# A change to a kernel

A Trainium2 kernel in raw Bass. Each change is traced through the code before it is run; then its result is given, and at the end why.

## The inputs

From the reference program:

~~~python
kernel_name = 'mk_adj_resnorm_d2_adj_r2_9432c3'
~~~

The reference program's inputs, by name, type and shape:

~~~text
x: float32 [5120, 64]
adj: float32 [5120, 5120]
L0_gnn_W_u: float32 [64, 64]
L0_gnn_diag_u: float32 [2048]
L0_gnn_par_u: float32 [2]
L0_gnn_W_i: float32 [64, 64]
L0_gnn_diag_i: float32 [3072]
L0_gnn_par_i: float32 [2]
L0_gnn_ln_gamma: float32 [64]
L0_gnn_ln_beta: float32 [64]
L1_gnn_W: float32 [64, 64]
L1_gnn_b: float32 [64]
~~~

## The kernel

This version passes the check below. Lines that stand in the diff are not repeated here, as marked.

~~~python
import concourse.bass as bass
from concourse import mybir
from contextlib import ExitStack
N = 5120
F = 64
P = 128
NB = N // P
JW = 512
JB = JW // P
NJ = N // JW
CB = 4
NQ = NB // CB
GB = 8
NG = NB // GB
RES = 2
# ... lines 16 to 35 stand in the diff
    x_rows = x.rearrange("(b p) f -> p b f", p=P)
    out_rows = out.rearrange("(b p) f -> p b f", p=P)
    adj_rows = adj.rearrange("(b p) j -> p b j", p=P)
    ctx = ExitStack()
    with ctx:
        def sb(name, shape, dt=f32):
            return ctx.enter_context(nc.sbuf_tensor(name, shape, dt))
# ... lines 43 to 91 stand in the diff
        consts_loaded = sem("consts_loaded")
        weights_loaded = sem("weights_loaded")
        slot_loaded = [sem(f"slot_loaded{i}") for i in range(NS)]
        spare_loaded = [sem(f"spare_loaded{i}") for i in range(SPARE)]
# ... lines 96 to 103 stand in the diff
        pool_chain = sem("pool_chain")
        weights_zeroed = sem("weights_zeroed")
        ident_ready = sem("ident_ready")
        fold_ready = sem("fold_ready")
        zeros_ready = sem("zeros_ready")
        ones_ready = sem("ones_ready")
        diagT_done = sem("diagT_done")
        xT_done = sem("xT_done")
        xT_ready = sem("xT_ready")
        xw_done = sem("xw_done")
        e_ready = sem("e_ready")
        z_ready = sem("z_ready")
        residual_ready = sem("residual_ready")
        t_done = sem("t_done")
# ... lines 118 to 125 stand in the diff
        h_read = sem("h_read")
        h_squared = sem("h_squared")
        h_rstd_ready = sem("h_rstd_ready")
        var_ready = sem("var_ready")
        root_ready = sem("root_ready")
        normed = sem("normed")
        x1_ready = sem("x1_ready")
        dinv_sum = sem("dinv_sum")
        dinv_root = sem("dinv_root")
        acc_done = sem("acc_done")
        oT_ready = sem("oT_ready")
        o_turned = sem("o_turned")
        o_read = sem("o_read")
        o_centred = sem("o_centred")
        o_squared = sem("o_squared")
        o_var = sem("o_var")
        o_root = sem("o_root")
        out_ready = sem("out_ready")
        dve_chain = sem("dve_chain")
        finish_chain = sem("finish_chain")
        def feat(v, n=GB):
            return v[:, :].unsqueeze(1).to_broadcast([P, n, F])
        def rows(v, n=GB, f=F):
            return v.unsqueeze(2).to_broadcast([P, n, f])
        def chunk(step, q):
            return slot[(step * NQ + q) % NS]
# ... lines 152 to 159 stand in the diff
                for m in range(RES * NQ)]
        block = ctx.enter_context(nc.Block())
        @block.sync
        def _(sp):
            def load(view, landed, q, J):
                sp.dma_start(view, adj_rows[:, q * CB:(q + 1) * CB, J * JW:(J + 1) * JW]).then_inc(landed, 16)
            for c in range(NJ * NQ):
                if c >= NS:
                    n = c - NS
                    if n % NQ == NQ - 1:
                        sp.wait_ge(t_done, n // NQ + 1)
                    else:
                        sp.wait_ge(chunk_summed, n // NQ * (NQ - 1) + n % NQ + 1)
                    sp.wait_ge(chunk_cut, c - NS + 1)
                load(slot[c % NS][:, :, :], slot_loaded[c % NS], c % NQ, (c // NQ + RES) % NJ)
# ... lines 175 to 183 stand in the diff
                    if k == 1 and q == NQ - 1:
                        sp.wait_ge(acc_done, s + 1)
                    elif k == 1:
                        sp.wait_ge(chunk_swept, m + 1)
                    else:
                        sp.wait_ge(chunk_swept, RES * (NQ - 1) + (k - 2) * RES * NQ + m + 1)
                    sp.dma_start(pair[m], adj_rows[:, m * WB:(m + 1) * WB, k * RES * JW:(k + 1) * RES * JW])\
                      .then_inc(resident(s, q)[1], 16)
        @block.gpsimd
        def _(pool):
            chain = [0]
            def link(ins):
                chain[0] += 1
                ins.then_inc(pool_chain, 1)
                pool.wait_ge(pool_chain, chain[0])
# ... lines 199 to 205 stand in the diff
            nc.gpsimd.memset(zeros[:, :], 0.0).then_inc(zeros_ready, 1)
            link(nc.gpsimd.memset(fold[:, :], 0.0))
            link(put(fold[:, :], 1.0, [[-1, F]], 0))
            put(fold[:, :], 1.0, [[-1, F]], -F).then_inc(fold_ready, 1)
            link(nc.gpsimd.memset(fold_t[:, :], 0.0))
            link(nc.gpsimd.memset(fold_t[:, F - 1:F], -1.0))
            for h in range(2):
                link(put(fold_t[:, 0:F - 1], 1.0, [[-1, F - 1]], -h * F))
                link(put(fold_t[:, F - 1:F], 0.0, [[0, 1]], -(h * F + F - 1)))
                put(fold_t[:, F:F + 1], 1.0, [[0, 1]], -(h * F + F - 1)).then_inc(fold_ready, 1)
                pool.wait_ge(fold_ready, 2 + h)
            pool.wait_ge(consts_loaded, 16 * 7)
            for g in range(NG):
                pool.wait_ge(e_ready, g + 1)
                Xg = X[:, g * GB:(g + 1) * GB, :]
                link(nc.gpsimd.tensor_scalar(Xg, Xg, 2.0, None, ALU.mult))
# ... lines 222 to 234 stand in the diff
                Yg = Y[g % 2][:, :, :]
                pool.wait_ge(h_read, g + 1)
                nc.gpsimd.tensor_tensor(SQ[:, :, :], Yg, Yg, ALU.mult).then_inc(h_squared, 1)
                pool.wait_ge(h_rstd_ready, g + 1)
                link(nc.gpsimd.tensor_tensor(Yg, Yg, rows(h_rstd[g % 2][:, :]), ALU.mult))
                link(nc.gpsimd.tensor_tensor(Yg, Yg, feat(gamma_b), ALU.mult))
                if g == 0:
                    pool.wait_ge(residual_ready, NG)
                nc.gpsimd.tensor_tensor(Yg, Yg, X[:, g * GB:(g + 1) * GB, :], ALU.add).then_inc(normed, 1)
            for g in range(NG):
                norm_h(g)
        @block.scalar
        def _(act):
            for g in range(NG):
                act.dma_start(X[:, g * GB:(g + 1) * GB, :], x_rows[:, g * GB:(g + 1) * GB, :])\
                   .then_inc(x_loaded[g], 16)
                if g == 0:
                    act.dma_start(diag[0:USERS, :], diag_u.rearrange("(b p) -> b p", p=P)).then_inc(consts_loaded, 16)
# ... lines 253 to 301 stand in the diff
            copy_xT(NG + 3)
            copy_xT(NG + 4)
            def copy_oT(J):
                if J < RES:
                    act.wait_ge(acc_done, J + 1)
                    act.wait_ge(h_turned, NG)
                else:
                    act.wait_ge(chunk_swept, RES * (NQ - 1) + J // RES * RES * NQ)
                    act.wait_ge(o_turned, J - RES + 1)
                nc.scalar.activation(turn[J % RES][:, :], bank[J % 4][:, :], ACT.Copy).then_inc(oT_ready, 1)
            def finish(J):
                par_ = J % RES
                act.wait_ge(o_centred, J + 1)
                nc.scalar.activation(Y[0][:, JB:2 * JB, :], Y[0][:, 0:JB, :], ACT.Square).then_inc(o_squared, 1)
                act.wait_ge(o_var, J + 1)
                nc.scalar.activation(std[:, 0:JB], var[:, 0:JB], ACT.Sqrt).then_inc(o_root, 1)
                act.wait_ge(out_ready, J + 1)
                act.dma_start(out_rows[:, J * JB:(J + 1) * JB, :], Y[1][:, par_ * JB:(par_ + 1) * JB, :])\
                   .then_inc(out_stored[par_], 16)
            for k in range(NJ // RES):
                for s in range(RES):
                    copy_oT(k * RES + s)
                for s in range(RES):
                    finish(k * RES + s)
            for i in range(2):
                act.wait_ge(out_stored[i], 16 * (NJ // 2))
        @block.vector
        def _(dve):
            chain = [0]
            def link(ins):
                chain[0] += 1
                ins.then_inc(dve_chain, 1)
                dve.wait_ge(dve_chain, chain[0])
            v = nc.vector
            dve.wait_ge(consts_loaded, 16 * 7)
            link(v.tensor_tensor(par2[:, 0:1], par[:, 0:1], par[:, 1:2], ALU.mult))
            link(v.tensor_tensor(par2[:, 1:2], par[:, 2:3], par[:, 3:4], ALU.mult))
            dve.wait_ge(diagT_done, 1)
            link(v.tensor_scalar(scale[:, 0:USERS], bank[5][:, 0:USERS], par2[:, 0:1], None, ALU.mult))
            link(v.tensor_scalar(scale[:, USERS:NB], bank[5][:, USERS:NB], par2[:, 1:2], None, ALU.mult))
            for g in range(NG):
                b0, b1_ = g * GB, (g + 1) * GB
                dve.wait_ge(xw_done, g + 1)
                link(v.tensor_tensor(C[:, :, :], xw_ps, rows(scale[:, b0:b1_]), ALU.mult))
                link(v.tensor_tensor(C[:, :, :], C[:, :, :], X[:, b0:b1_, :], ALU.add))
                link(v.tensor_reduce(rsum[:, :], C[:, :, :], AX, ALU.add))
                v.scalar_tensor_tensor(E[:, b0:b1_, 0:F - 1], rows(rsum[:, :], GB, F - 1), -1.0 / F,
                                       C[:, :, 0:F - 1], ALU.mult, ALU.add).then_inc(e_ready, 1)
            def copy_tT(step):
                dve.wait_ge(t_done, step + 1)
# ... lines 352 to 394 stand in the diff
            link(v.tensor_scalar(mask[:, 0:late], deg[:, NB - late:NB], 1.0, None, ALU.add))
            v.tensor_scalar(dinv[:, :], mask[:, :], 1.2e-38, None, ALU.max).then_inc(dinv_sum, 1)
            dve.wait_ge(dinv_root, 1)
            link(v.tensor_scalar(mask[:, :], mask[:, :], 0.0, None, ALU.is_gt))
            link(v.reciprocal(dinv[:, :], dinv[:, :]))
            link(v.tensor_tensor(dinv[:, :], dinv[:, :], mask[:, :], ALU.mult))
            def inverse_std(n, dst):
                v.tensor_scalar(var[:, :], rsum[:, :], 1.0 / F, EPS, ALU.mult, ALU.add).then_inc(var_ready, 1)
                dve.wait_ge(root_ready, n + 1)
                return v.reciprocal(dst, std[:, :])
            def stats_h(g, n):
                dve.wait_ge(h_turned, g + 1)
                v.tensor_copy(Y[g % 2][:, :, :], h_turn).then_inc(h_read, 1)
                if g == NG - 1:
                    make_z(0)
                dve.wait_ge(h_squared, g + 1)
                link(v.tensor_reduce(rsum[:, :], SQ[:, :, :], AX, ALU.add))
                inverse_std(n, h_rstd[g % 2][:, :]).then_inc(h_rstd_ready, 1)
            def norm_y(g, n):
                dve.wait_ge(normed, g + 1)
                Yg = Y[g % 2][:, :, :]
                link(v.tensor_reduce(rsum[:, :], Yg, AX, ALU.add))
                link(v.scalar_tensor_tensor(C[:, :, :], rows(rsum[:, :]), -1.0 / F, Yg, ALU.mult, ALU.add))
                link(v.tensor_tensor(Yg, C[:, :, :], C[:, :, :], ALU.mult))
                link(v.tensor_reduce(rsum[:, :], Yg, AX, ALU.add))
                link(inverse_std(n, rstd[:, :]))
                v.tensor_tensor(X[:, g * GB:(g + 1) * GB, :], C[:, :, :], rows(rstd[:, :]), ALU.mult)\
                 .then_inc(x1_ready, 1)
            def make_z(g):
                dve.wait_ge(xw_done, NG + g + 1)
                v.tensor_tensor(E[:, g * GB:(g + 1) * GB, :], xw_ps, rows(dinv[:, g * GB:(g + 1) * GB]),
                                ALU.mult).then_inc(z_ready, 1)
            for n, (what, g) in enumerate(NORMS):
                if what == "h":
                    stats_h(g, n)
                else:
                    norm_y(g, n)
                if (what, g) == ("y", NG - 2):
                    make_z(1)
            for g in range(2, NG):
                make_z(g)
            def finish(J):
                i = J % RES
                o, sq, r = Y[0][:, 0:JB, :], Y[0][:, JB:2 * JB, :], rstd[:, 0:JB]
                stage = Y[1][:, i * JB:(i + 1) * JB, :]
                blocks = slice(J * JB, (J + 1) * JB)
                def after(n, ins):
                    ins.then_inc(finish_chain, 1)
                    dve.wait_ge(finish_chain, J * 6 + n)
                dve.wait_ge(o_turned, J + 1)
                if J >= 1:
                    dve.wait_ge(out_ready, J)
                v.tensor_tensor(o, o_turn[i], E[:, blocks, :], ALU.add).then_inc(o_read, 1)
                dve.wait_ge(o_read, J + 1)
                after(1, v.tensor_tensor(o, o, rows(dinv[:, blocks], JB), ALU.mult))
                after(2, v.tensor_tensor(o, o, feat(bias_b, JB), ALU.add))
                after(3, v.scalar_tensor_tensor(o, o, 0.0, X[:, blocks, :], ALU.max, ALU.add))
                after(4, v.tensor_reduce(rsum[:, 0:JB], o, AX, ALU.add))
                v.scalar_tensor_tensor(o, rows(rsum[:, 0:JB], JB), -1.0 / F, o, ALU.mult, ALU.add)\
                 .then_inc(o_centred, 1)
                dve.wait_ge(o_squared, J + 1)
                after(5, v.tensor_reduce(rsum[:, 0:JB], sq, AX, ALU.add))
                v.tensor_scalar(var[:, 0:JB], rsum[:, 0:JB], 1.0 / F, EPS, ALU.mult, ALU.add).then_inc(o_var, 1)
                dve.wait_ge(o_root, J + 1)
                after(6, v.reciprocal(r, std[:, 0:JB]))
                if J >= RES:
                    dve.wait_ge(out_stored[i], J // RES * 16)
                v.tensor_tensor(stage, o, rows(r, JB), ALU.mult).then_inc(out_ready, 1)
            for J in range(NJ):
                finish(J)
        @block.tensor
        def _(pe):
            mm = nc.tensor.matmul
            pe.wait_ge(ident_ready, 1)
            pe.wait_ge(consts_loaded, 16 * 7)
            nc.tensor.transpose(bank[5][:, 0:NB], diag[:, :], ident[0:NB, 0:NB]).then_inc(diagT_done, 1)
            pe.wait_ge(weights_loaded, 16 * 6)
            def transpose_rows(g):
                for i in range(GB // 2):
                    b = g * GB + 2 * i
                    last = nc.tensor.transpose(xT_ps[:, i * P:(i + 1) * P],
                                               X[:, b:b + 2, :].rearrange("p b f -> p (b f)"), ident[:, :])
                last.then_inc(xT_done, 1)
# ... lines 478 to 484 stand in the diff
                return mm(acc[half[b % 2], :], E[:, b, :], view[:, b % CB, :], start=(b < 2), stop=(b >= NB - 2))
            def project_x(g):
                pe.wait_ge(x_loaded[g], 16)
                if g >= 1:
                    pe.wait_ge(xT_ready, g)
                transpose_rows(g)
                if g >= 1:
                    pe.wait_ge(e_ready, g)
                project(g, 0 if g * GB < USERS else 1)
            project_x(0)
            project_x(1)
            pe.wait_ge(zeros_ready, 1)
            for _ in range(WARM):
                for g in range(NG):
                    mm(bank[g][:, :], zeros[:, 0:P], zeros[:, :], start=True, stop=True)
            for g in range(NG):
                if g + 1 < NG and g > 0:
                    project_x(g + 1)
                if g == 0:
# ... lines 504 to 512 stand in the diff
                pe.wait_ge(tT_ready, step + 1)
                for jb in range(JB):
# ... lines 515 to 529 stand in the diff
                    pe.wait_ge(h_read, g)
                for k in range(CB):
# ... lines 532 to 590 stand in the diff
                transpose_rows(g)
            def project_x1(g):
                if g >= 1:
                    pe.wait_ge(z_ready, g)
                project(NG + g, 2)
            def out_sweep(s, q):
                view, landed, loads = resident(s, q)
                pe.wait_ge(landed, loads * 16)
                for b in range(q * CB, (q + 1) * CB):
                    last = sweep(bank[s], view, b)
                last.then_inc(chunk_swept if q < NQ - 1 else acc_done, 1)
            def pair_sweep(k, m):
                landed, loads = resident(m % RES, m // RES)[1:]
                pe.wait_ge(landed, (loads + k) * 16)
                for s in range(RES):
                    for b in range(m * WB, (m + 1) * WB):
                        last = mm(bank[(k * RES + s) % 4][half[b % 2], :], E[:, b, :],
                                  pair[m][:, b % WB, s * JW:(s + 1) * JW], start=(b < 2), stop=(b >= NB - 2))
                last.then_inc(chunk_swept, 1)
            def turn_o(J):
                pe.wait_ge(oT_ready, J + 1)
                if J == 0:
                    pe.wait_ge(h_read, NG)
                if J >= RES:
                    pe.wait_ge(o_read, J - RES + 1)
                for jb in range(JB):
                    last = mm(o_turn[J % RES][:, jb, :], turn[J % RES][:, jb * P:(jb + 1) * P], fold[:, :],
                              start=True, stop=True)
                last.then_inc(o_turned, 1)
            def first_round(lo, hi):
                for q in range(lo, hi):
                    pe.wait_ge(z_ready, q * CB // GB + 1)
                    for s in range(RES):
                        out_sweep(s, q)
            transpose_x1(0)
            turn_h(NG - 1)
            project_x1(0)
            transpose_x1(1)
            project_x1(1)
            transpose_x1(2)
            first_round(0, 2)
            project_x1(2)
            transpose_x1(3)
            first_round(2, 4)
            project_x1(3)
            first_round(4, 7)
            transpose_x1(4)
            first_round(7, 8)
            project_x1(4)
            first_round(8, NQ)
            for k in range(1, NJ // RES):
                if k >= 2:
                    pe.wait_ge(oT_ready, (k - 1) * RES)
                for m in range(RES * NQ):
                    pair_sweep(k, m)
                    if m == 1:
                        for s in range(RES):
                            turn_o((k - 1) * RES + s)
            for s in range(RES):
                turn_o(NJ - RES + s)
_INS = ['x', 'adj', 'L0_gnn_W_u', 'L0_gnn_diag_u', 'L0_gnn_par_u', 'L0_gnn_W_i', 'L0_gnn_diag_i',
        'L0_gnn_par_i', 'L0_gnn_ln_gamma', 'L0_gnn_ln_beta', 'L1_gnn_W', 'L1_gnn_b']
def kernel(**inputs):
    import numpy as _np
    import concourse.bacc as _bacc
    from concourse import mybir as _mybir
    from concourse.bass_utils import run_bass_kernel_spmd as _run
    nc = _bacc.Bacc("TRN2", target_bir_lowering=False, num_devices=1)
    arrays, args = {}, []
    for name in _INS:
        a = _np.ascontiguousarray(inputs[name])
        arrays[f"in_{name}_dram"] = a
        args.append(nc.dram_tensor(f"in_{name}_dram", a.shape, _mybir.dt.from_np(a.dtype), kind="ExternalInput").ap())
    args.append(nc.dram_tensor("out_dram", (N, F), _mybir.dt.float32, kind="ExternalOutput").ap())
    build(nc, *args)
    r = _run(nc, [arrays], core_ids=[0])
    return r.results[0]["out_dram"]
~~~

## The check

Each version is built for the chip and then run in the instruction-level simulator with its race detector on. The run must end, and the outputs must be finite and agree with the reference within bounds. A version can fail by a data race, a semaphore race, a deadlock, NaN or inf, wrong values, a read of memory that it has not written, or a refusal by the build. The simulator fills memory that was never written with NaN and refuses most reads of bytes that still belong to an earlier tile.

## Change 1, to the kernel above

~~~diff
--- before.py
+++ after.py
@@ -16,20 +16,20 @@
 USERS = 2048 // P
 HS = NG * JB
 Q32 = 32
-NS = 13
-NU = NG * (NJ - 1)
+NS = 9
+UNITS = 2
+UQ = 4
 SPARE = NB // CB * RES - NS
-T_UNITS = 4
-ACT_MOVES = [(1, 0), (2, 1), (3, 2), (0, 3), (2, 0), (1, 3), (3, 1)]
-DVE_MOVES = [(0, 0), (1, 1), (2, 2), (3, 3)]
-POOL_MOVES = [(0, 1), (1, 2), (2, 3), (3, 0), (0, 2)]
+T_GROUPS = 7
+ACT_MOVES = [(a, c) for a in range(4) for c in range(4) if (a + c) % 2]
+POOL_MOVES = [(a, c) for a in range(4) for c in range(4) if (a + c) % 2 == 0]
+ACT_COPIES = [(a, d) for a in range(4) for d in range(1, 4) if (a + d) % 2]
+DVE_COPIES = [(a, d) for a in range(4) for d in range(1, 4) if (a + d) % 2 == 0]
 EPS = 1e-5
 NORMS = [("h", 0)] + [v for g in range(1, NG) for v in (("h", g), ("y", g - 1))] + [("y", NG - 1)]
-ROOT_AFTER = [9, 12, 14, 16, 18, 19]
-WARM = 4
+WARM = 1
 def build(nc, x, adj, W_u, diag_u, par_u, W_i, diag_i, par_i, gamma, beta, W1, b1, out):
     f32 = mybir.dt.float32
-    bf16 = mybir.dt.bfloat16
     ALU = mybir.AluOpType
     ACT = mybir.ActivationFunctionType
     AX = mybir.AxisListType.X
@@ -43,49 +43,52 @@
         def sem(name):
             return ctx.enter_context(nc.semaphore(name))
         slot = [sb(f"slot{i}", [P, CB, JW]) for i in range(NS)]
-        cut = [sb(f"cut{i}", [P, 4, 2, JW]) for i in range(2)]
-        turned = [sb(f"turned{i}", [P, 4, 2, JW]) for i in range(2)]
+        cut = [sb(f"cut{i}", [P, 4, 2, 2, JW]) for i in range(UNITS)]
+        cut_last = sb("cut_last", [P, 4, 2, JW])
+        turned = sb("turned", [P, 4, 2, JW])
         WB = CB // RES
         X = sb("X", [P, NB, F])
         E = sb("E", [P, NB, F])
-        T = [sb(f"T{i}", [P, JB, F + 1]) for i in range(2)]
-        spare_of = [v[:, :, :, :].rearrange("p c h j -> p (c h j)") for v in (*cut, *turned)]
-        spare = [spare_of[i // 2][:, i % 2 * CB * JW:(i % 2 + 1) * CB * JW].rearrange("p (b j) -> p b j", b=CB)
-                 for i in range(SPARE)]
-        adjT = [spare_of[3][:, (2 + i) * 2 * JW:(3 + i) * 2 * JW].rearrange("p (e j) -> p e j", e=2)
-                for i in range(2)]
+        T = [sb(f"T{i}", [P, JB, 4, F]) for i in range(2)]
+        before = T[1][:, :, :, :].rearrange("p b d f -> p (b d f)")
+        after = T[0][:, :, :, :].rearrange("p b d f -> p (b d f)")
+        zeros = before[:, 0:512]
+        Wd = [before[:, 512:640], before[:, 640:768], sb("W_out", [P, P])[:, :]]
+        diag = before[0:NB, 768:768 + P]
+        Y = [after[:, i * GB * F:(i + 1) * GB * F].rearrange("p (b f) -> p b f", f=F) for i in range(2)]
+        spare_of = [(cut_last, "p c h j -> p (c h j)", 2), (cut[0], "p c h e j -> p (c h e j)", 4),
+                    (cut[1], "p c h e j -> p (c h e j)", 4), (turned, "p c h j -> p (c h j)", 2)]
+        spare = [v.rearrange(merge)[:, i * CB * JW:(i + 1) * CB * JW].rearrange("p (b j) -> p b j", b=CB)
+                 for v, merge, n in [(t[(slice(None),) * len(t.shape)], m, n) for t, m, n in spare_of] for i in range(n)]
         turn = [sb(f"turn{i}", [P, JW]) for i in range(2)]
         xT = turn[1][:, :]
-        Y = [sb(f"Y{i}", [P, GB, F]) for i in range(2)]
         C = sb("C", [P, GB, F])
         SQ = sb("SQ", [P, GB, F])
         ident = sb("ident", [P, P])
         fold = sb("fold", [P, F])
         fold_t = sb("fold_t", [P, F + 1])
-        zeros = sb("zeros", [P, 512], bf16)
-        Wd = sb("Wd", [P, 3, 2 * F])
         gamma_b = sb("gamma_b", [P, F])
         beta_b = sb("beta_b", [P, F])
         bias_b = sb("bias_b", [P, F])
         par = sb("par", [P, 4])
         par2 = sb("par2", [P, 2])
-        diag = sb("diag", [NB, P])
         scale = sb("scale", [P, NB])
         deg = sb("deg", [P, NB])
         dinv = sb("dinv", [P, NB])
-        mask = sb("mask", [P, NB])
+        mask = scale
         rsum = sb("rsum", [P, GB])
         var = sb("var", [P, GB])
         std = sb("std", [P, GB])
         rstd = sb("rstd", [P, GB])
         h_rstd = [sb(f"h_rstd{i}", [P, GB]) for i in range(2)]
-        bank = [ctx.enter_context(nc.psum_tensor(f"bank{i}", [P, 512], f32)) for i in range(8)]
+        acc = ctx.enter_context(nc.psum_tensor("acc", [P, 4, 512], f32))
+        bank = [acc[:, i, :] for i in range(4)]
+        bank += [ctx.enter_context(nc.psum_tensor(f"bank{i}", [P, 512], f32))[:, :] for i in range(4, 8)]
         half = [slice(0, F), slice(F, 2 * F)]
         t_acc = bank[5]
-        t_turn = bank[5][:, 0:JB * (F + 1)].rearrange("p (b f) -> p b f", f=F + 1)
+        t_turn = bank[6][:, 0:JB * (F + 1)].rearrange("p (b f) -> p b f", f=F + 1)
         h_turn = bank[5][:, :].rearrange("p (b f) -> p b f", f=F)
         o_turn = [bank[4 + i][:, 0:JB * F].rearrange("p (b f) -> p b f", f=F) for i in range(2)]
-        tr = [bank[6], bank[7]]
         xT_ps = bank[6]
         xw_ps = bank[7][:, :].rearrange("p (b f) -> p b f", f=F)
         x_loaded = [sem(f"x_loaded{g}") for g in range(NG)]
@@ -96,8 +99,8 @@
         chunk_summed = sem("chunk_summed")
         chunk_cut = sem("chunk_cut")
         moved_act = sem("moved_act")
-        moved_dve = sem("moved_dve")
         moved_pool = sem("moved_pool")
+        unit_used = sem("unit_used")
         turned_used = sem("turned_used")
         chunk_swept = sem("chunk_swept")
         out_stored = [sem(f"out_stored{i}") for i in range(2)]
@@ -118,8 +121,8 @@
         tT_ready = sem("tT_ready")
         t_turned = sem("t_turned")
         t_ready = sem("t_ready")
-        tr_done = sem("tr_done")
-        adjT_ready = [sem(f"adjT_ready{i}") for i in range(2)]
+        spread_act = sem("spread_act")
+        spread_dve = sem("spread_dve")
         h_done = sem("h_done")
         hT_ready = sem("hT_ready")
         h_turned = sem("h_turned")
@@ -152,8 +155,9 @@
         def loads_before(i):
             return len(range(i, NJ * NQ, NS))
         def resident(s, q):
-            if s == 0 and q < SPARE:
-                return spare[q], spare_loaded[q], 1
+            m = s * NQ + q
+            if m < SPARE:
+                return spare[m], spare_loaded[m], 1
             i = ((NJ - RES + s) * NQ + q) % NS
             return slot[i][:, :, :], slot_loaded[i], loads_before(i)
         pair = [resident(m % RES, m // RES)[0].rearrange("p b j -> p (b j)").rearrange("p (b j) -> p b j", b=WB)
@@ -175,9 +179,15 @@
                 if c == 0:
                     sp.wait_ge(weights_loaded, 16 * 6)
                     sp.wait_ge(consts_loaded, 16 * 7)
-            sp.wait_ge(turned_used, NU)
-            for q in range(SPARE):
-                load(spare[q], spare_loaded[q], q, 0)
+            for m in range(SPARE):
+                if m == 0:
+                    sp.wait_ge(moved_act, NJ * len(ACT_MOVES))
+                    sp.wait_ge(moved_pool, NJ * len(POOL_MOVES))
+                elif m in (2, 6):
+                    sp.wait_ge(h_done, 1 if m == 2 else 2)
+                elif m == 10:
+                    sp.wait_ge(h_done, 3)
+                load(spare[m], spare_loaded[m], m % NQ, m // NQ)
             for k in range(1, NJ // RES):
                 for m in range(RES * NQ):
                     s, q = m % RES, m // RES
@@ -199,7 +209,8 @@
             def put(v, value, pattern, base):
                 return nc.gpsimd.affine_select(out=v, in_=v, compare_op=ALU.not_equal, fill=value,
                                                base=base, pattern=pattern, channel_multiplier=1)
-            nc.gpsimd.memset(Wd[:, :, :], 0.0).then_inc(weights_zeroed, 1)
+            for w in Wd:
+                nc.gpsimd.memset(w, 0.0).then_inc(weights_zeroed, 1)
             link(nc.gpsimd.memset(ident[:, :], 0.0))
             put(ident[:, :], 1.0, [[-1, P]], 0).then_inc(ident_ready, 1)
             nc.gpsimd.memset(E[:, :, F - 1:F], 1.0).then_inc(ones_ready, 1)
@@ -222,13 +233,13 @@
                 nc.gpsimd.tensor_tensor(Xg, Xg, feat(beta_b), ALU.add).then_inc(residual_ready, 1)
             pool.wait_ge(residual_ready, NG)
             moves = 0
-            for u in range(NU):
-                pool.wait_ge(chunk_cut, 2 * u + 2)
-                if u >= 2:
-                    pool.wait_ge(turned_used, u - 1)
+            for step in range(NJ):
+                pool.wait_ge(chunk_cut, (step + 1) * NQ)
+                if step >= 1:
+                    pool.wait_ge(turned_used, step)
                 for a, c in POOL_MOVES:
-                    nc.gpsimd.tensor_copy(turned[u % 2][c * Q32:(c + 1) * Q32, a, :, :],
-                                          cut[u % 2][a * Q32:(a + 1) * Q32, c, :, :]).then_inc(moved_pool, 1)
+                    nc.gpsimd.tensor_copy(turned[c * Q32:(c + 1) * Q32, a, :, :],
+                                          cut_last[a * Q32:(a + 1) * Q32, c, :, :]).then_inc(moved_pool, 1)
                     moves += 1
                     pool.wait_ge(moved_pool, moves)
             def norm_h(g):
@@ -253,49 +264,61 @@
                     act.dma_start(diag[USERS:NB, :], diag_i.rearrange("(b p) -> b p", p=P)).then_inc(consts_loaded, 16)
                     act.dma_start(par[:, 0:2], par_u.unsqueeze(0).to_broadcast([P, 2])).then_inc(consts_loaded, 16)
                     act.dma_start(par[:, 2:4], par_i.unsqueeze(0).to_broadcast([P, 2])).then_inc(consts_loaded, 16)
-                    act.wait_ge(weights_zeroed, 1)
+                    act.wait_ge(weights_zeroed, 3)
                     for i, w in enumerate((W_u, W_i, W1)):
                         for r in range(2):
-                            act.dma_start(Wd[r * F:(r + 1) * F, i, r * F:(r + 1) * F], w)\
+                            act.dma_start(Wd[i][r * F:(r + 1) * F, r * F:(r + 1) * F], w)\
                                .then_inc(weights_loaded, 16)
             for v, d in ((gamma_b, gamma), (beta_b, beta), (bias_b, b1)):
                 act.dma_start(v[:, :], d.unsqueeze(0).to_broadcast([P, F])).then_inc(consts_loaded, 16)
             def copy_xT(n):
                 act.wait_ge(xT_done, n + 1)
                 nc.scalar.activation(xT, xT_ps[:, :], ACT.Copy).then_inc(xT_ready, 1)
-            def copy_adjT(e, n):
-                act.wait_ge(tr_done, n + 1)
-                nc.scalar.activation(adjT[n % 2][:, e, :], tr[e][:, :], ACT.Copy).then_inc(adjT_ready[e], 1)
+            def spread_T(step):
+                act.wait_ge(t_ready, 2 * step + 1)
+                for a, d in ACT_COPIES:
+                    c = (a + d) % 4
+                    nc.scalar.activation(T[step % 2][a * Q32:(a + 1) * Q32, :, d, :],
+                                         T[step % 2][c * Q32:(c + 1) * Q32, :, 0, :], ACT.Copy).then_inc(spread_act, 1)
+            def move(step):
+                act.wait_ge(chunk_cut, (step + 1) * NQ)
+                if step >= 1:
+                    act.wait_ge(turned_used, step)
+                for a, c in ACT_MOVES:
+                    nc.scalar.activation(turned[c * Q32:(c + 1) * Q32, a, :, :],
+                                         cut_last[a * Q32:(a + 1) * Q32, c, :, :], ACT.Copy).then_inc(moved_act, 1)
             for g in range(NG):
                 copy_xT(g)
-            for u in range(NU):
-                act.wait_ge(chunk_cut, 2 * u + 2)
-                if u >= 2:
-                    act.wait_ge(turned_used, u - 1)
-                for a, c in ACT_MOVES:
-                    nc.scalar.activation(turned[u % 2][c * Q32:(c + 1) * Q32, a, :, :],
-                                         cut[u % 2][a * Q32:(a + 1) * Q32, c, :, :], ACT.Copy).then_inc(moved_act, 1)
+            for step in range(NJ):
+                spread_T(step)
+                move(step)
             act.wait_ge(dinv_sum, 1)
             nc.scalar.activation(dinv[:, :], dinv[:, :], ACT.Sqrt).then_inc(dinv_root, 1)
             def root(n):
                 act.wait_ge(var_ready, n + 1)
                 nc.scalar.activation(std[:, :], var[:, :], ACT.Sqrt).then_inc(root_ready, 1)
             def copy_hT(g):
-                act.wait_ge(h_done, g + 1)
+                act.wait_ge(h_done, 2 if g < NG - 1 else 3)
                 if g >= 2:
                     act.wait_ge(h_turned, g - 1)
-                nc.scalar.activation(turn[g % 2][:, :].rearrange("p (k a r) -> p a k r", k=CB, r=Q32),
-                                     bank[g][:, :].rearrange("p (a k r) -> p a k r", k=CB, r=Q32),
+                if g < NG - 1:
+                    sums = acc[:, :, g * P:(g + 1) * P].rearrange("p a (k r) -> p a k r", r=Q32)
+                else:
+                    sums = bank[4].rearrange("p (a k r) -> p a k r", k=CB, r=Q32)
+                nc.scalar.activation(turn[g % 2][:, :].rearrange("p (k a r) -> p a k r", k=CB, r=Q32), sums,
                                      ACT.Copy).then_inc(hT_ready, 1)
-            for n in range(HS):
-                for e in range(2):
-                    copy_adjT(e, n)
-                if n % JB == 1 and n >= JB:
-                    copy_hT(n // JB - 1)
-                if n in ROOT_AFTER:
-                    root(ROOT_AFTER.index(n))
-            copy_hT(NG - 1)
-            for g, n in enumerate(range(len(ROOT_AFTER), len(NORMS))):
+            copy_hT(0)
+            copy_hT(1)
+            root(0)
+            root(1)
+            copy_hT(2)
+            root(2)
+            copy_hT(3)
+            root(3)
+            root(4)
+            copy_hT(4)
+            root(5)
+            for g, n in enumerate(range(6, len(NORMS))):
                 root(n)
                 if g < 3:
                     copy_xT(NG + g)
@@ -352,43 +375,40 @@
                 v.tensor_copy(turn[0][:, :], t_acc[:, :]).then_inc(tT_ready, 1)
             def copy_t(step, i):
                 dve.wait_ge(t_turned, step + 1)
-                v.tensor_copy(T[i][:, :, :], t_turn).then_inc(t_ready, 1)
+                v.tensor_copy(T[i][:, :, 0, :], t_turn[:, :, 0:F]).then_inc(t_ready, 1)
                 v.tensor_copy(deg[:, step * JB:(step + 1) * JB], t_turn[:, :, F]).then_inc(t_ready, 1)
+                dve.wait_ge(t_ready, 2 * step + 1)
+                for a, d in DVE_COPIES:
+                    c = (a + d) % 4
+                    v.tensor_copy(T[i][a * Q32:(a + 1) * Q32, :, d, :],
+                                  T[i][c * Q32:(c + 1) * Q32, :, 0, :]).then_inc(spread_dve, 1)
             def cut_chunk(c):
-                u, h = c // 2, c % 2
+                step, q = c // NQ, c % NQ
                 dve.wait_ge(slot_loaded[c % NS], (c // NS + 1) * 16)
-                if u >= 2 and h == 0:
-                    dve.wait_ge(moved_act, (u - 1) * len(ACT_MOVES))
-                    dve.wait_ge(moved_pool, (u - 1) * len(POOL_MOVES))
-                    dve.wait_ge(moved_dve, (u - 1) * len(DVE_MOVES))
-                v.transpose(cut[u % 2][:, :, h, :].rearrange("p c (j k r) -> p j k c r", j=JB, r=Q32),
+                if q < UNITS * UQ:
+                    u = q // UQ
+                    if step >= 1 and q % UQ == 0:
+                        dve.wait_ge(unit_used, (step - 1) * UNITS + u + 1)
+                    to = cut[u][:, :, q % 2, q % UQ // 2, :]
+                else:
+                    if step >= 1 and q == UNITS * UQ:
+                        dve.wait_ge(moved_act, step * len(ACT_MOVES))
+                        dve.wait_ge(moved_pool, step * len(POOL_MOVES))
+                    to = cut_last[:, :, q % 2, :]
+                v.transpose(to.rearrange("p c (j k r) -> p j k c r", j=JB, r=Q32),
                             slot[c % NS][:, :, :].rearrange("p k (j c r) -> p j k c r", j=JB, r=Q32))\
                  .then_inc(chunk_cut, 1)
-            def move(u):
-                dve.wait_ge(chunk_cut, 2 * u + 2)
-                if u >= 2:
-                    dve.wait_ge(turned_used, u - 1)
-                for a, c in DVE_MOVES:
-                    v.tensor_copy(turned[u % 2][c * Q32:(c + 1) * Q32, a, :, :],
-                                  cut[u % 2][a * Q32:(a + 1) * Q32, c, :, :]).then_inc(moved_dve, 1)
-            for c in range(4):
+            for c in range(NQ):
                 cut_chunk(c)
-            move(0)
             copy_tT(0)
             copy_t(0, 0)
-            for u in range(NU):
-                turn_due = u % NG == T_UNITS
-                step = u // NG + 1
-                if turn_due:
-                    copy_tT(step)
-                if u + 2 < NU:
-                    cut_chunk(2 * u + 4)
-                if turn_due:
-                    copy_t(step, step % 2)
-                if u + 2 < NU:
-                    cut_chunk(2 * u + 5)
-                if u + 1 < NU:
-                    move(u + 1)
+            for step in range(1, NJ):
+                for q in range(UQ):
+                    cut_chunk(step * NQ + q)
+                copy_tT(step)
+                copy_t(step, step % 2)
+                for q in range(UQ, NQ):
+                    cut_chunk(step * NQ + q)
             dve.wait_ge(t_ready, 2 * NJ)
             late = RES * JB
             link(v.tensor_scalar(mask[:, late:NB], deg[:, 0:NB - late], 1.0, None, ALU.add))
@@ -478,7 +498,7 @@
             def project(n, w):
                 pe.wait_ge(xT_ready, n + 1)
                 for i in range(GB // 2):
-                    last = mm(bank[7][:, i * P:(i + 1) * P], xT[:, i * P:(i + 1) * P], Wd[:, w, :],
+                    last = mm(bank[7][:, i * P:(i + 1) * P], xT[:, i * P:(i + 1) * P], Wd[w],
                               start=True, stop=True)
                 last.then_inc(xw_done, 1)
             def sweep(acc, view, b):
@@ -504,9 +524,9 @@
                     pe.wait_ge(ones_ready, 1)
                 pe.wait_ge(e_ready, g + 1)
                 for q in range(g * GB // CB, (g + 1) * GB // CB):
-                    pe.wait_ge(slot_loaded[q], 16)
+                    pe.wait_ge(slot_loaded[q % NS], (q // NS + 1) * 16)
                     for b in range(q * CB, (q + 1) * CB):
-                        last = sweep(t_acc, slot[q], b)
+                        last = sweep(t_acc, chunk(0, q), b)
                     last.then_inc(chunk_summed if q < NQ - 1 else t_done, 1)
             pe.wait_ge(fold_ready, 3)
             def turn_t(step):
@@ -515,15 +535,6 @@
                     last = mm(t_turn[:, jb, :], turn[0][:, jb * P:(jb + 1) * P], fold_t[:, :], start=True, stop=True)
                 last.then_inc(t_turned, 1)
             turn_t(0)
-            def transpose_adj(n):
-                gp, jb = n // JB, n % JB
-                for m in range(2 * CB):
-                    for e in range(2):
-                        last = nc.tensor.transpose(tr[e][:, :].rearrange("p (h a k r) -> p h k a r", h=2, k=CB, r=Q32)
-                                                   [:, m // CB, m % CB],
-                                                   chunk(NJ - 1, 2 * gp + m // CB)[half[e], m % CB, jb * P:(jb + 1) * P],
-                                                   ident[half[e], half[e]])
-                last.then_inc(tr_done, 1)
             def turn_h(g):
                 pe.wait_ge(hT_ready, g + 1)
                 if g >= 1:
@@ -532,59 +543,61 @@
                     last = nc.tensor.transpose(bank[5][:, :].rearrange("p (h k f) -> p k h f", h=2, f=F)[:, k],
                                                turn[g % 2][:, k * P:(k + 1) * P], ident[:, :])
                 last.then_inc(h_turned, 1)
+            def t_pairs(step, lo, hi):
+                for p in range(lo, hi):
+                    q = p // 2
+                    if p % 2 == 0:
+                        c = step * NQ + q
+                        pe.wait_ge(slot_loaded[c % NS], (c // NS + 1) * 16)
+                    for b in (2 * p, 2 * p + 1):
+                        last = sweep(t_acc, chunk(step, q), b)
+                    if p == HS - 1:
+                        last.then_inc(t_done, 1)
+                    elif p % 2 == 1:
+                        last.then_inc(chunk_summed, 1)
+            def h_group(step, u, jb):
+                for c in range(4):
+                    for a in range(4):
+                        rows_a = slice(a * Q32, (a + 1) * Q32)
+                        for h in range(2):
+                            last = mm(acc[half[h], a, u * 2 * P:(u + 1) * 2 * P], T[step % 2][rows_a, jb, (c - a) % 4, :],
+                                      cut[u][rows_a, c, h, :, jb * P:(jb + 1) * P],
+                                      start=False, stop=False, skip_group_check=True)
+                return last
+            def h_last(step, jb):
+                for h in range(2):
+                    last = mm(bank[4][half[h], :], T[step % 2][:, jb, 0, :], turned[:, :, h, jb * P:(jb + 1) * P],
+                              start=False, stop=False, skip_group_check=True)
+                return last
             def h_step(step):
-                pe.wait_ge(t_ready, step * 2 + 2)
-                for gp in range(NG):
-                    u = step * NG + gp
-                    if gp < T_UNITS:
-                        first, last_pair = gp * HS // T_UNITS, (gp + 1) * HS // T_UNITS
-                    else:
-                        first = last_pair = 0
-                    for jb in range(JB):
-                        for p in range(first + jb * (last_pair - first) // JB, first + (jb + 1) * (last_pair - first) // JB):
-                            q = p // 2
-                            if p % 2 == 0:
-                                c = (step + 1) * NQ + q
-                                pe.wait_ge(slot_loaded[c % NS], (c // NS + 1) * 16)
-                            for b in (2 * p, 2 * p + 1):
-                                last = sweep(t_acc, chunk(step + 1, q), b)
-                            if p == HS - 1:
-                                last.then_inc(t_done, 1)
-                            elif p % 2 == 1:
-                                last.then_inc(chunk_summed, 1)
-                        if gp == T_UNITS and jb == 1:
-                            turn_t(step + 1)
-                        if jb == 0:
-                            pe.wait_ge(moved_act, (u + 1) * len(ACT_MOVES))
-                            pe.wait_ge(moved_dve, (u + 1) * len(DVE_MOVES))
-                            pe.wait_ge(moved_pool, (u + 1) * len(POOL_MOVES))
-                        for h in range(2):
-                            last = mm(bank[gp][half[h], :], T[step % 2][:, jb, 0:F],
-                                      turned[u % 2][:, :, h, jb * P:(jb + 1) * P],
-                                      start=False, stop=False, skip_group_check=True)
-                    last.then_inc(turned_used, 1)
-            def last_h_step():
-                step = NJ - 1
-                transpose_adj(0)
-                pe.wait_ge(t_ready, step * 2 + 2)
-                for n in range(HS):
-                    gp, jb = n // JB, n % JB
-                    if n % JB == 2 and n >= JB:
-                        turn_h(gp - 1)
-                    for e in range(2):
-                        pe.wait_ge(adjT_ready[e], n + 1)
-                    if n + 1 < HS:
-                        transpose_adj(n + 1)
-                    for h in range(2):
-                        last = mm(bank[gp][half[h], :], T[step % 2][:, jb, 0:F],
-                                  adjT[n % 2][:, :, h * JW // 2:(h + 1) * JW // 2],
-                                  start=False, stop=False, skip_group_check=True)
+                final = step == NJ - 1
+                for n in range(UNITS * JB):
+                    u, jb = n // JB, n % JB
+                    if not final and n < T_GROUPS:
+                        t_pairs(step + 1, n * HS // T_GROUPS, (n + 1) * HS // T_GROUPS)
+                    if n == 0:
+                        pe.wait_ge(t_ready, step * 2 + 2)
+                        pe.wait_ge(spread_act, (step + 1) * len(ACT_COPIES))
+                        pe.wait_ge(spread_dve, (step + 1) * len(DVE_COPIES))
+                    if jb == 0:
+                        pe.wait_ge(chunk_cut, step * NQ + (u + 1) * UQ)
+                    last = h_group(step, u, jb)
                     if jb == JB - 1:
-                        last.then_inc(h_done, 1)
+                        last.then_inc(unit_used if not final else h_done, 1)
+                if not final:
+                    turn_t(step + 1)
+                pe.wait_ge(moved_act, (step + 1) * len(ACT_MOVES))
+                pe.wait_ge(moved_pool, (step + 1) * len(POOL_MOVES))
+                for jb in range(JB):
+                    if final and jb >= 2:
+                        turn_h(jb - 2)
+                    last = h_last(step, jb)
+                last.then_inc(turned_used if not final else h_done, 1)
             pe.wait_ge(xT_ready, NG)
-            for step in range(NJ - 1):
+            for step in range(NJ):
                 h_step(step)
-            last_h_step()
+            turn_h(2)
+            turn_h(3)
             def transpose_x1(g):
                 pe.wait_ge(x1_ready, g + 1)
                 pe.wait_ge(xT_ready, NG + g)
~~~

### Trace

1. Diff in order.
- Constants: NS 13→9, UNITS=2, UQ=4, SPARE=20-9=11, T_GROUPS=7. ACT_MOVES and POOL_MOVES hold 8 each; ACT_COPIES and DVE_COPIES hold 6 each. WARM is 1.
- Buffers: `cut` [P,4,2,2,JW] twice, `cut_last`, a single `turned`, and `T` [P,JB,4,F]. zeros, Wd[0:2] and diag alias T[1]; Y aliases T[0]; mask is scale. PSUM `acc` covers banks 0-3, and t_turn moves to bank 6.
- Semaphores: `unit_used`, `spread_act`, `spread_dve` are new; moved_dve, tr_done, adjT_ready go.
- SP spare loads, Pool/ACT moves, ACT spread and hT copies, DVE cuts, and PE h_step/h_group/h_last are rewritten.

2. Space. Old slots plus cut and turned: 13·8192+4·16384=172032. New: 9·8192+2·32768+2·16384=172032, equal. The new T pair and W_out take 8704 bytes; the removed T, Y, zeros, Wd, diag and mask took 2080+4096+1024+1536+512+160=9408. The full sum is 172032 + X,E 20480 + 8704 + turn 4096 + C,SQ 4096 + ident/fold/fold_t 1028 + three feature vectors 768 + small items 696 = 211900, below the usable space of about 208 KiB, and smaller than a version that builds.

3. Do aliases in T[1] die before T[1] is written? The first write is `copy_t(1,1)`, after t_turned 2. PE issues `turn_t(1)` in h_step(0), behind diag's transpose, the WARM matmuls and all five project calls with Wd[0], Wd[1]. Matmuls complete in program order, and the DMAs and memsets were waited on by PE. W_out is separate. `weights_zeroed` 3 matches three memsets. diag columns 768:896 miss zeros and Wd.

4. Y in T[0]: the first write is stats_h(0), after h_turned 1. Step 9 uses T[1]; T[0] was last read in step 8, ahead of `turn_h(0)` on PE. ACT and DVE spreads into T[0] were waited on by PE through spread_act and spread_dve.

5. Index meaning. The 32×32 transpose gives cut[a*32+r, c, h, e, (j,k,p')] = slot[a*32+p', k, j*128+c*32+r]. h_group contracts over r, so it needs T row block c at partitions a. `(c - a) % 4` is d, and the spread puts block (a+d)%4 there. d=1..3 gives 12 copies, 6+6, and d=0 is the original, so every T byte read is written. With q = 4u+2e+h, column u*256+e*128 is group g=2u+e, as copy_hT reads it. `turned[c, a]` from `cut_last[a, c]` has 16 pairs, 8+8; bank 4 columns are (a,k,r), as copied.

6. PSUM rules. `acc[half[h], a, ...]` gives each row tile its own bank, so different row tiles never access one at the same time, as the Trainium skill's PSUM page requires. K=32 operands start at 0/32/64/96 on both sides; outputs start at 0 or 64, N=256. The TensorE page lists those row positions. For the start=False sums the bits are set: WARM writes all 512 columns of banks 0-4 with zeros, start=True, and nothing clears them later before the sums.

7. Does t_turn in bank 6 collide? copy_xT(0..4) readers ended before `project` passed xT_ready 5. turn_t(s+1) follows the t_ready 2s+2 wait, so DVE's read of t_turn(s), deg included, is over. t_pairs(s+1) overwrites t_acc only after turn_t(s) waited tT_ready. transpose_x1 comes much later.

8. WAR on cut. DVE at step s, q=0 waits unit_used 2(s-1)+1, and q=4 waits 2(s-1)+2; PE raises two per non-final step, 18 in all, and step 9 needs 18. cut_last waits moved counts 8s. PE waits chunk_cut 10s+4 and 10s+8.

9. WAR on T and turned. copy_t(s) follows turn_t(s), issued in h_step(s-1), after h_step(s-2) ended. ACT and Pool moves wait turned_used s; the final step needs 9 and nine are raised.

10. Does nine-slot loading deadlock? Chunk 9 needs chunk 0 summed and cut; DVE cuts after the fifth e, and PE reaches q=9 only after e_ready 5, so both proceed. In h_step(s), pairs per n are 0-1, 2-4, 5-7, 8-10, 11-13, 14-16, 17-19.
At n=5, q=8 needs chunk 10s+9 cut; that cut waits for moves of s-1, which need chunk_cut 10s and turned_used s-1, both past.
At n=6, q=9 needs chunk 10(s+1) cut, which needs unit_used 2s+1, raised at n=3. turn_t(s+1) needs DVE to cut q=0..3, loaded by then, and t_done from n=6. h_last(s) needs moves after chunk_cut 10(s+1); DVE can finish those since q=8,9 wait only for moves of s-1.

11. Tail. SP loads cut_last bytes after 80+80 moves, cut[0] after h_done 1, cut[1] after 2, turned after 3: all readers have ended. Twelve spare views exist and 11 are used. m=11..19 map to chunks 91..99, slots 1..8,0, loads 11 (12 for slot 0): distinct and last in each slot.

12. Root and copy order. ACT runs hT0, hT1, root0, root1, hT2, root2, hT3, root3, root4, hT4, root5. turn_h(1) needs h_read 1, which DVE does before asking root 0. hT2 needs h_turned 1, and hT4 needs h_turned 3, available before root 5 (h3). root 6 (y2) precedes copy_xT(5), which feeds make_z(0) before root 7. turn[1] was last read by turn_h(3), ahead of transpose_x1(0) on PE. No cycle appears.

13. Same-engine reads: DVE waits t_ready 2s+1 before reading T's d=0 part; in-order DVE makes that the first increment. Pool waits after each move. mask=scale is written long after scale's last read.

14. Weighing: no fault found. The riskiest access is the 32-row matmul into `acc`, closed by `acc[half[h], a, ...]`, one bank per row tile; a builder limit on row position 96 is the residual doubt. The forecast is a pass.

Verdict before the run: it passes the check (chance of passing: 85 in 100).

### Result

The version passed the check. It also gave the right result on a Trainium2 chip.

## Why change 1 passed

A near version failed with a data race:

~~~text
PsumBankConflict: PSUM bank conflict (core 0): Activation READ(bank6) and the earlier DVE READ(bank6) both use PSUM bank 6, partitions 32-63, and nothing orders them: the earlier instruction is DVE instruction #37 and engine Activation is only synchronized with DVE instructions through #35.
Prior Instruction I-1212 : DVE TensorCopy out=[dt.float32@deg_set:[[40, 128], [1, 4]]] in=[dt.float32@bank6_set+64:[[512, 128], [65, 4]]]  update:S[t_ready]++1
[cut]
~~~

From that version to this one:

~~~diff
--- before.py
+++ after.py
@@ -276,9 +276,9 @@
                 nc.scalar.activation(xT, xT_ps[:, :], ACT.Copy).then_inc(xT_ready, 1)
             def spread_T(step):
-                act.wait_ge(t_turned, step + 1)
+                act.wait_ge(t_ready, 2 * step + 1)
                 for a, d in ACT_COPIES:
                     c = (a + d) % 4
                     nc.scalar.activation(T[step % 2][a * Q32:(a + 1) * Q32, :, d, :],
-                                         t_turn[c * Q32:(c + 1) * Q32, :, 0:F], ACT.Copy).then_inc(spread_act, 1)
+                                         T[step % 2][c * Q32:(c + 1) * Q32, :, 0, :], ACT.Copy).then_inc(spread_act, 1)
             def move(step):
                 act.wait_ge(chunk_cut, (step + 1) * NQ)
@@ -299,5 +299,5 @@
                 nc.scalar.activation(std[:, :], var[:, :], ACT.Sqrt).then_inc(root_ready, 1)
             def copy_hT(g):
-                act.wait_ge(h_done, g // 2 + 1)
+                act.wait_ge(h_done, 2 if g < NG - 1 else 3)
                 if g >= 2:
                     act.wait_ge(h_turned, g - 1)
@@ -378,8 +378,9 @@
                 v.tensor_copy(T[i][:, :, 0, :], t_turn[:, :, 0:F]).then_inc(t_ready, 1)
                 v.tensor_copy(deg[:, step * JB:(step + 1) * JB], t_turn[:, :, F]).then_inc(t_ready, 1)
+                dve.wait_ge(t_ready, 2 * step + 1)
                 for a, d in DVE_COPIES:
                     c = (a + d) % 4
                     v.tensor_copy(T[i][a * Q32:(a + 1) * Q32, :, d, :],
-                                  t_turn[c * Q32:(c + 1) * Q32, :, 0:F]).then_inc(spread_dve, 1)
+                                  T[i][c * Q32:(c + 1) * Q32, :, 0, :]).then_inc(spread_dve, 1)
             def cut_chunk(c):
                 step, q = c // NQ, c % NQ
@@ -581,6 +582,4 @@
                     if jb == 0:
                         pe.wait_ge(chunk_cut, step * NQ + (u + 1) * UQ)
-                    if final and u == 1 and jb % 2 == 1:
-                        turn_h(jb // 2)
                     last = h_group(step, u, jb)
                     if jb == JB - 1:
@@ -591,4 +590,6 @@
                 pe.wait_ge(moved_pool, (step + 1) * len(POOL_MOVES))
                 for jb in range(JB):
+                    if final and jb >= 2:
+                        turn_h(jb - 2)
                     last = h_last(step, jb)
                 last.then_inc(turned_used if not final else h_done, 1)
~~~

The easiest place to break was spreading T to the other row groups. `copy_t` makes two DVE reads of bank 6: the T copy, then the `deg` copy.

The near version's ACT spread waited only on `t_turned` and read `t_turn` in bank 6. Its message names that pair: an Activation read and DVE instruction #37, whose output is `deg`, on partitions 32-63. The first entry of `ACT_COPIES` is (0, 1), so c = 1, which is those partitions.

The deciding rule is in the message and in the Trainium skill's PSUM page: two engines may not touch one bank and quadrant at once, even when both only read. The skill page reports wrong data from such reads on silicon; the near version on a chip is not run.

Here the spread reads `T[step % 2][c * Q32:(c + 1) * Q32, :, 0, :]`, in SBUF, after `act.wait_ge(t_ready, 2 * step + 1)`. The source change is essential: that count covers only the T copy, so the `deg` read may still be running. DVE spreads from SBUF too, after its own wait.

A sibling risk lies in `copy_hT`. Both units write all four `acc` banks, so the old `g // 2 + 1` would let ACT read at count 1 while PE writes unit 1, likely a second conflict (not run). Waiting for 2 closes it.

The trace in hindsight. The forecast was right. The space sum recounts to 211900 bytes, the pair splits to 0, 2, 5, 8, 11, 14, 17, 20, and `unit_used` to 18.

The reasons were incomplete. Step 7 cleared bank 6 for PE against DVE, but did not ask whether ACT reads it beside `deg`. Step 13 tested the `t_ready` wait for DVE only. Step 12 listed the `copy_hT` order without the `h_done` 2 that keeps ACT off the `acc` banks during unit 1.

Step 14 named the 32-row matmul as riskiest, and its doubt, "a builder limit on row position 96", is settled by the build and by the correct chip run.

To carry over. When a change shares a PSUM result among engines, list every reader of that bank and quadrant, reads against reads included, and check that a wait orders each pair or that all but one engine reads an SBUF copy instead.
